# A change to a kernel

A Trainium2 kernel in Tile. Each change is traced through the code before it is run; then its result is given, and at the end why.

## The inputs

The reference program's inputs, by name, type and shape:

~~~text
L0_attn_x: float32 [2, 4096, 256]
L0_attn_sin: float32 [1024, 16]
L0_attn_cos: float32 [1024, 16]
L0_attn_decay: float32 [16, 2, 1]
L0_attn_Wq: float32 [256, 256]
L0_attn_Wv: float32 [256, 256]
L0_attn_Wo: float32 [256, 256]
L0_attn_Wg: float32 [256, 256]
L0_attn_ln_g: float32 [256]
L0_attn_ln_b: float32 [256]
L0_ffn_gate_W: float32 [256, 8]
L0_ffn_W1: float32 [8, 256, 512]
L0_ffn_b1: float32 [8, 512]
L0_ffn_W2: float32 [8, 512, 256]
L0_ffn_b2: float32 [8, 256]
~~~

## The kernel

This version passes the check below.

~~~python
from contextlib import ExitStack
import concourse.bass as bass
import concourse.tile as tile
from concourse import mybir
from concourse.bass import ds, ts
from concourse.masks import make_identity
from concourse._compat import with_exitstack
FP = mybir.dt.float32
I32 = mybir.dt.int32
AF = mybir.ActivationFunctionType
ALU = mybir.AluOpType
AX = mybir.AxisListType
P = 128
TB = 512
NT = TB // P
SL = 256
EPS = 1e-5
FEW = 5
FIRST = 3
LAG = 1
ENG = mybir.EngineType
IN_ORDER = {ENG.PE, ENG.DVE, ENG.Activation, ENG.SP}
SYNC = mybir.DependencyInfo(mybir.DependencyClass.Sync, mybir.DependencyReason.DATA)
GROUPS = (12, 4)
@with_exitstack
def kernel_body(
    ctx: ExitStack,
    tc: tile.TileContext,
    x: bass.AP,
    decay: bass.AP,
    wqT: bass.AP,
    wvT: bass.AP,
    wgT: bass.AP,
    woT: bass.AP,
    ln_g: bass.AP,
    ln_b: bass.AP,
    gate_w: bass.AP,
    w1: bass.AP,
    b1: bass.AP,
    w2: bass.AP,
    b2: bass.AP,
    out: bass.AP,
):
    nc = tc.nc
    B, L, D = x.shape
    H = decay.shape[0]
    E, _, F = w1.shape
    NC = D // P
    NF = F // P
    NB = B * L // TB
    BPS = L // TB
    DH = D // H
    assert sum(GROUPS) == NB
    xb = x.rearrange("b (n t p) d -> (b n) p t d", t=NT, p=P)
    ob = out.rearrange("b (n t p) d -> (b n) p t d", t=NT, p=P)
    const = ctx.enter_context(tc.tile_pool(name="const", bufs=1))
    ctx.enter_context(tc.manual_schedule(engines=IN_ORDER))
    work = ctx.enter_context(tc.tile_pool(name="work", bufs=2))
    small = ctx.enter_context(tc.tile_pool(name="small", bufs=2))
    slot = ctx.enter_context(tc.tile_pool(name="slot", bufs=2))
    ROW = D + 8
    KEPT = NC * F + D + NF + 1
    dram = ctx.enter_context(tc.tile_pool(name="dram", bufs=1, space=bass.MemoryType.DRAM))
    ps_a = ctx.enter_context(tc.tile_pool(name="ps_a", bufs=3, space=bass.MemoryType.PSUM))
    ps_y = ctx.enter_context(tc.tile_pool(name="ps_y", bufs=2, space=bass.MemoryType.PSUM))
    ps_s = ctx.enter_context(tc.tile_pool(name="ps_s", bufs=3, space=bass.MemoryType.PSUM))
    lam_col = const.tile([P, NC], FP, tag="lam_col", name="lam_col")
    x_tiles = {}
    WIDE = 5
    wide_done = []
    def wide_tile(name):
        wide_done.append(False)
        t = work.tile([P, NT, D], FP, tag="x", name=name, bufs=WIDE)
        return t, len(wide_done) - 1
    def wide_is_free():
        return wide_done[-WIDE]
    def load_x(i):
        t, k = wide_tile(f"x_{i}")
        nc.sync.dma_start(out=t, in_=xb[i])
        x_tiles[i] = t, k
    def load_square(name, w):
        t = const.tile([P, NC, D], FP, tag=name, name=name)
        nc.sync.dma_start(out=t, in_=w.rearrange("(c p) o -> p c o", p=P))
        return t
    load_x(0)
    lam_row = const.tile([1, H], FP, tag="lam_row", name="lam_row")
    nc.sync.dma_start(out=lam_row, in_=decay[:, 1, :].rearrange("h x -> x h"))
    wv_sb = load_square("wv_sb", wvT)
    wg_sb = load_square("wg_sb", wgT)
    wq_sb = load_square("wq_sb", wqT)
    lng_sb = const.tile([P, NC], FP, tag="lng", name="lng_sb")
    nc.sync.dma_start(out=lng_sb, in_=ln_g)
    lnb_sb = const.tile([P, NC], FP, tag="lnb", name="lnb_sb")
    nc.sync.dma_start(out=lnb_sb, in_=ln_b)
    wo_sb = load_square("wo_sb", woT)
    gw_sb = const.tile([P, NC, E], FP, tag="gw", name="gw_sb")
    nc.sync.dma_start(out=gw_sb, in_=gate_w.rearrange("(c p) e -> p c e", p=P))
    ident = const.tile([P, P], FP, tag="ident", name="ident")
    make_identity(nc, ident)
    ones = const.tile([P, P], FP, tag="ones", name="ones")
    nc.vector.memset(ones, 1.0)
    tri = const.tile([P, P], FP, tag="tri", name="tri")
    nc.gpsimd.memset(tri, 0.0)
    nc.gpsimd.affine_select(
        out=tri, in_=tri, compare_op=ALU.is_gt, fill=-1.0, base=0,
        pattern=[[1, P]], channel_multiplier=-1,
    )
    lam_ch = const.tile([1, H, DH], FP, tag="lam_ch", name="lam_ch")
    nc.vector.tensor_copy(lam_ch, lam_row.unsqueeze(2).broadcast_to([1, H, DH]))
    eps_sb = const.tile([P, 1], FP, tag="eps", name="eps_sb")
    nc.vector.memset(eps_sb, EPS)
    half_neg = const.tile([P, NT, 1], FP, tag="half_neg", name="half_neg")
    nc.vector.memset(half_neg, -0.5)
    rank_sb = const.tile([P, NT, E], FP, tag="rank", name="rank_sb")
    for e in range(E):
        nc.vector.memset(rank_sb[:, :, e : e + 1], float(E - e))
    within = const.tile([P, E, NT + 1], FP, tag="within", name="within")
    nc.vector.memset(within, 1.0)
    nc.vector.memset(within[:, :, 0:1], 0.0)
    takes = []
    for k in range(2):
        takes.append(const.tile([P, E, NT + 1], FP, tag=f"take_{k}", name=f"take_{k}"))
        nc.vector.memset(takes[k][:, :, NT:], 0.0)
    load_x(1)
    load_x(2)
    kept = const.tile([P, E, KEPT], FP, tag="kept", name="kept")
    w2_sb = const.tile([P, E, NF, D], FP, tag="w2_sb", name="w2_sb")
    for e in range(E):
        nc.vector.memset(kept[:, e, KEPT - 1 :], float(E - e))
    def keep(e, after):
        dma = nc.sync.dma_start(
            out=w2_sb[:, e, :, :], in_=w2[e].rearrange("(c p) d -> p c d", p=P)
        )
        if after is not None:
            tc.add_manual_dep(dma.ins, after, SYNC, reason="not all at once")
        at = 0
        for src, n in (
            (w1[e].rearrange("(c p) f -> p c f", p=P), NC),
            (b2[e : e + 1].partition_broadcast(P), 1),
            (b1[:, ts(e, NF)].unsqueeze(1), 1),
        ):
            size = n * src.shape[-1]
            nc.sync.dma_start(
                out=kept[:, e, at : at + size].rearrange("p (c f) -> p c f", c=n), in_=src
            )
            at += size
    MAXS = 21
    m_tab = const.tile([1, MAXS, E], FP, tag="m_tab", name="m_tab")
    nc.gpsimd.iota(m_tab, [[1, MAXS], [0, E]], base=0, channel_multiplier=0,
                   allow_small_or_imprecise_dtypes=True)
    row_tab = const.tile([1, 2, MAXS, E], FP, tag="row_tab", name="row_tab")
    nc.gpsimd.iota(row_tab[:, 1], [[0, MAXS], [1, E]], base=0, channel_multiplier=0,
                   allow_small_or_imprecise_dtypes=True)
    m_rows = const.tile([1, 4, E], FP, tag="m_rows", name="m_rows")
    nc.vector.tensor_scalar_mul(m_rows, m_tab[:, :4, :], float(SL))
    NONE = 2 * TB * max(GROUPS)
    zeros = const.tile([P, 1, D], FP, tag="zeros", name="zeros")
    nc.gpsimd.memset(zeros, 0.0)
    none = const.tile([P, 2 * E - 1, ROW - D], FP, tag="none", name="none")
    nc.gpsimd.iota(none, [[P, 2 * E - 1], [0, ROW - D]], base=NONE, channel_multiplier=1,
                   allow_small_or_imprecise_dtypes=True)
    nc.gpsimd.memset(none[:, :, 1:2], 0.0)
    def put_none(rows, k, n):
        rows = rows.rearrange("(n p) d -> p n d", p=P)
        return (
            nc.gpsimd.dma_start(out=rows[:, :, :D], in_=zeros.broadcast_to([P, n, D])),
            nc.gpsimd.dma_start(out=rows[:, :, D:], in_=none[:, k : k + n, :]),
        )
    no_rows = dram.tile([E * P, ROW], FP, tag="no_rows", name="no_rows")
    number = const.tile([P, NT, ROW - D], FP, tag="number", name="number")
    nc.gpsimd.iota(number, [[2 * P, NT], [0, ROW - D]], base=0, channel_multiplier=2,
                   allow_small_or_imprecise_dtypes=True)
    class Group:
        def __init__(self, k, n_blocks):
            self.k, self.n_blocks = k, n_blocks
            self.full = max(0, 4 * n_blocks - 7)
            self.rest = 8 * n_blocks + 7 - 2 * self.full
            assert self.rest <= MAXS
            self.cap = n_blocks * TB + P
            self.dump = E * self.cap
            rows = self.dump + (E - 1) * P
            self.xs = dram.tile([rows, ROW], FP, tag=f"xs_{k}", name=f"xs_{k}")
            self.ys = dram.tile(
                [NONE + (2 * E - 1) * P, D], FP, tag=f"ys_{k}", name=f"ys_{k}"
            )
            self.first = const.tile([P, E], FP, tag=f"first_{k}", name=f"first_{k}")
            nc.gpsimd.iota(self.first, [[self.cap, E]], base=0, channel_multiplier=0,
                           allow_small_or_imprecise_dtypes=True)
            self.base = self.first
            self.taken = const.tile([1, E], FP, tag=f"taken_{k}", name=f"taken_{k}")
            nc.vector.memset(self.taken, 0.0)
            self.filled = []
            self.stored = []
            self.dumps = const.tile([1, MAXS, 1], FP, tag=f"dumps_{k}", name=f"dumps_{k}")
            nc.vector.tensor_scalar(
                self.dumps, m_tab[:, :, 0:1], float(E - 1 - self.rest), 0.0, ALU.add, ALU.max
            )
            nc.vector.tensor_scalar(
                self.dumps, self.dumps, float(P), float(self.dump), ALU.mult, ALU.add
            )
            self.off = const.tile([1, MAXS, E], FP, tag=f"off_{k}", name=f"off_{k}")
            nc.vector.scalar_tensor_tensor(
                self.off, m_tab, float(P), self.dumps.broadcast_to([1, MAXS, E]),
                ALU.mult, ALU.subtract,
            )
        def put(self, dma, filled=None):
            key = f"xs_{self.k}"
            tc.declare_no_dep(dma.ins, group=key, reason="rows of their own")
            tc.add_to_no_dep_group(key, dma.ins)
            (self.filled if filled is None else filled).append(dma.ins.name)
        def put_none(self, row, e):
            self.put(nc.gpsimd.dma_start(out=self.xs[ds(row, P), :], in_=no_rows[ts(e, P), :]))
        def get(self, dma, writers):
            tc.add_to_no_dep_group(f"xs_{self.k}", dma.ins)
            for name in writers:
                tc.add_manual_dep(dma.ins, name, SYNC, reason="rows written before")
        def store(self, dma):
            key = f"ys_{self.k}"
            tc.declare_no_dep(dma.ins, group=key, reason="rows of their own")
            tc.add_to_no_dep_group(key, dma.ins)
            self.stored.append(dma.ins.name)
    groups = [Group(k, n) for k, n in enumerate(GROUPS)]
    def put_nones(after):
        for dma in put_none(no_rows, 0, E):
            tc.add_manual_dep(dma.ins, after, SYNC, reason="weights come first")
        for gr in groups:
            for dma in put_none(gr.xs[gr.dump :, :], E, E - 1):
                tc.add_manual_dep(dma.ins, after, SYNC, reason="weights come first")
                gr.put(dma)
    place = {}
    for gr in groups:
        for j in range(gr.n_blocks):
            place[len(place)] = (gr, j)
    def rstd_of(var, name, last=False):
        n = var.shape[1]
        r = small.tile([P, n, 1], FP, tag="rstd", name=f"rstd_{name}", bufs=6)
        if last:
            nc.scalar.activation(r, var, AF.Sqrt, bias=eps_sb)
            nc.vector.reciprocal(r, r)
            return r
        nc.vector.tensor_scalar_add(r, var, EPS)
        nc.gpsimd.tensor_tensor(r, r, half_neg[:, :n, :], ALU.pow)
        return r
    def row_stats(src, name):
        mv = small.tile([P, NT, 2], FP, tag="mv", name=f"mv_{name}")
        for t in range(NT):
            st = small.tile([P, 6], FP, tag="bnst", name=f"bnst_{name}_{t}", bufs=4)
            nc.vector.bn_stats(st, src(t))
            nc.vector.bn_aggr(mv[:, t, :], st)
        return mv
    def normalise(dst, src, mv, r, name):
        less = small.tile([P, 2, 1], FP, tag="less2", name=f"less_{name}")
        nc.vector.scalar_tensor_tensor(
            less, mv[:, 2:, 0:1], -1.0, r[:, 2:, :], ALU.mult, ALU.mult
        )
        for t in range(2):
            nc.vector.tensor_scalar(
                dst[:, t, :], src(t), mv[:, t, 0:1], r[:, t, :], ALU.subtract, ALU.mult
            )
        for t in range(2, NT):
            nc.scalar.activation(
                dst[:, t, :], src(t), AF.Identity, bias=less[:, t - 2, :], scale=r[:, t, :]
            )
    def columns_of(src, dst, name):
        for c in range(NC):
            pt = ps_a.tile([P, TB], FP, tag="pa", name=f"pt_{name}_{c}")
            for t in range(NT):
                nc.tensor.transpose(pt[:, ts(t, P)], src[:, t, ts(c, P)], ident)
            nc.scalar.copy(dst[:, c, :], pt)
    def project(w, xT, o, name):
        ps = ps_a.tile([P, TB], FP, tag="pa", name=name)
        for c in range(NC):
            last = nc.tensor.matmul(
                ps, w[:, c, ts(o, P)], xT[:, c, :], start=(c == 0), stop=(c == NC - 1)
            )
        projected[0] = last.ins.name
        return ps
    projected = [None]
    states = {}
    x1s = {}
    slots = []
    def attention(i):
        x_t, x_k = x_tiles.pop(i)
        xT = work.tile([P, NC, TB], FP, tag="xT", name=f"xT_{i}", bufs=1)
        columns_of(x_t, xT, f"x_{i}")
        yield
        state = work.tile([P, NC, TB], FP, tag="state", name=f"state_{i}")
        for o in range(NC):
            v_ps = project(wv_sb, xT, o, f"v_{i}_{o}")
            first = i % BPS == 0
            nc.vector.tensor_tensor_scan(
                state[:, o, :],
                lam_col[:, o : o + 1].broadcast_to([P, TB]),
                v_ps,
                0.0 if first else states[i - 1][:, o, TB - 1 : TB],
                ALU.mult,
                ALU.add,
            )
        states[i] = state
        yield
        gate = work.tile([P, NC, TB], FP, tag="gate", name=f"gate_{i}")
        for o in range(NC):
            g_ps = project(wg_sb, xT, o, f"g_{i}_{o}")
            nc.scalar.activation(gate[:, o, :], g_ps, AF.Tanh, scale=0.5)
            nc.vector.scalar_tensor_tensor(
                gate[:, o, :], gate[:, o, :], 1.0, g_ps, ALU.add, ALU.mult
            )
        yield
        y = work.tile([P, NC, TB], FP, tag="y", name=f"y_{i}", bufs=1)
        for o in range(NC):
            q_ps = project(wq_sb, xT, o, f"q_{i}_{o}")
            nc.vector.tensor_tensor(y[:, o, :], q_ps, state[:, o, :], ALU.mult)
        yield
        yn = work.tile([P, NT, D], FP, tag="y", name=f"yn_{i}", bufs=1)
        yt = []
        for t2 in range(NT // 2):
            pt = ps_y.tile([P, 2, D], FP, tag="py", name=f"yt_{i}_{t2}")
            for u in range(2):
                for c in range(NC):
                    nc.tensor.transpose(
                        pt[:, u, ts(c, P)], y[:, c, ts(2 * t2 + u, P)], ident
                    )
            yt.append(pt)
        mv = row_stats(lambda t: yt[t // 2][:, t % 2, :], f"y{i}")
        r = rstd_of(mv[:, :, 1:2], f"y{i}")
        yield
        normalise(yn, lambda t: yt[t // 2][:, t % 2, :], mv, r, f"y{i}")
        yield
        yg = work.tile([P, NC, TB], FP, tag="yg", name=f"yg_{i}", bufs=1)
        for c in range(NC):
            pt = ps_a.tile([P, TB], FP, tag="pa", name=f"yc_{i}_{c}")
            for t in range(NT):
                nc.tensor.transpose(pt[:, ts(t, P)], yn[:, t, ts(c, P)], ident)
            nc.scalar.activation(
                yg[:, c, :], pt, AF.Identity,
                bias=lnb_sb[:, c : c + 1], scale=lng_sb[:, c : c + 1],
            )
            nc.vector.tensor_tensor(yg[:, c, :], yg[:, c, :], gate[:, c, :], ALU.mult)
        yield
        rr = work.tile([P, NT, ROW], FP, tag="x1", name=f"x1_{i}", bufs=3)
        nc.vector.tensor_scalar_add(rr[:, :, D:], number, float(2 * TB * place[i][1]))
        for t2 in range(NT // 2):
            o_ps = ps_a.tile([P, 2, D], FP, tag="pa", name=f"ao_{i}_{t2}")
            for u in range(2):
                for c in range(NC):
                    nc.tensor.matmul(
                        o_ps[:, u, :], yg[:, c, ts(2 * t2 + u, P)], wo_sb[:, c, :],
                        start=(c == 0), stop=(c == NC - 1),
                    )
            nc.vector.tensor_tensor(
                rr[:, 2 * t2 : 2 * t2 + 2, :D], o_ps, x_t[:, 2 * t2 : 2 * t2 + 2, :], ALU.add
            )
        wide_done[x_k] = True
        x1 = rr
        mv = row_stats(lambda t: rr[:, t, :D], f"a{i}")
        r = rstd_of(mv[:, :, 1:2], f"a{i}")
        yield
        normalise(x1[:, :, :D], lambda t: rr[:, t, :D], mv, r, f"a{i}")
        x1s[i] = x1
        yield
        x1T = work.tile([P, NC, TB], FP, tag="x1T", name=f"x1T_{i}", bufs=1)
        columns_of(x1, x1T, f"x1_{i}")
        yield
        lg_ps = ps_y.tile([P, NT, E], FP, tag="py", name=f"lg_{i}")
        for t in range(NT):
            for c in range(NC):
                nc.tensor.matmul(
                    lg_ps[:, t, :], x1T[:, c, ts(t, P)], gw_sb[:, c, :],
                    start=(c == 0), stop=(c == NC - 1),
                )
        def stat(name):
            return small.tile([P, NT, 1], FP, tag=name, name=f"{name}_{i}")
        def row(name):
            return small.tile([P, NT, E], FP, tag=name, name=f"{name}_{i}")
        def wide(s):
            return s.broadcast_to([P, NT, E])
        m = stat("m")
        nc.vector.tensor_reduce(m, lg_ps, AX.X, ALU.max)
        less = small.tile([P, NT, E + 1], FP, tag="less_lg", name=f"less_lg_{i}")
        nc.vector.tensor_tensor(less[:, :, :E], lg_ps, wide(m), ALU.subtract)
        hot = small.tile([P, 2, NT, E], FP, tag="hot", name=f"hot_{i}")
        eq = row("eq")
        nc.vector.scalar_tensor_tensor(
            eq, less[:, :, :E], 0.0, rank_sb, ALU.is_equal, ALU.mult
        )
        first = x1[:, :, D + 1 : D + 2]
        nc.vector.tensor_reduce(first, eq, AX.X, ALU.max)
        nc.vector.tensor_tensor(hot[:, 0], eq, wide(first), ALU.is_equal)
        rest = row("rest")
        nc.vector.scalar_tensor_tensor(
            rest, hot[:, 0], -3.0e38, less[:, :, :E], ALU.mult, ALU.add
        )
        nc.vector.tensor_reduce(less[:, :, E:], rest, AX.X, ALU.max)
        g = small.tile([P, NT, E + 1], FP, tag="g", name=f"g_{i}")
        nc.scalar.activation(g, less, AF.Exp)
        eq2 = row("eq2")
        nc.vector.tensor_tensor(eq2, rest, wide(less[:, :, E:]), ALU.is_equal)
        nc.vector.tensor_tensor(eq2, eq2, rank_sb, ALU.mult)
        best = stat("best")
        nc.vector.tensor_reduce(best, eq2, AX.X, ALU.max)
        nc.vector.tensor_tensor(hot[:, 1], eq2, wide(best), ALU.is_equal)
        gr, j = place[i]
        taken = takes[i % 2]
        nc.vector.tensor_tensor(
            taken[:, :, :NT].rearrange("p e t -> p t e"), hot[:, 0], hot[:, 1], ALU.add
        )
        upto = small.tile([P, E * (NT + 1)], FP, tag="upto", name=f"upto_{i}")
        nc.vector.tensor_tensor_scan(
            upto, within.rearrange("p e t -> p (e t)"), taken.rearrange("p e t -> p (e t)"),
            0.0, ALU.mult, ALU.add,
        )
        den = stat("den")
        nc.vector.tensor_reduce(den, g[:, :, :E], AX.X, ALU.add)
        nc.vector.scalar_tensor_tensor(den, den, 1e-8, g[:, :, E:], ALU.mult, ALU.add)
        nc.vector.tensor_scalar_add(den, den, 1.0)
        nc.vector.reciprocal(den, den)
        second = x1[:, :, D + 3 : D + 4]
        nc.vector.tensor_tensor(second, g[:, :, E:], den, ALU.mult)
        nc.vector.tensor_tensor(x1[:, :, D + 2 : D + 3], den, second, ALU.subtract)
        yield
        n_ps = ps_y.tile([P, E, NT + 1], FP, tag="py", name=f"n_{i}")
        nc.tensor.matmul(n_ps, ones, upto, start=True, stop=False)
        nc.tensor.matmul(
            n_ps, tri, taken.rearrange("p e t -> p (e t)"), start=False, stop=True
        )
        at = row("at")
        nc.vector.tensor_tensor(
            at, n_ps[:, :, :NT].rearrange("p e t -> p t e"),
            gr.base.unsqueeze(1).broadcast_to([P, NT, E]), ALU.add,
        )
        base = small.tile([P, E], FP, tag=f"base", name=f"base_{i}")
        nc.vector.tensor_tensor(base, n_ps[:, :, NT], gr.base, ALU.add)
        gr.base = base
        nc.vector.tensor_tensor(
            hot, hot, at.unsqueeze(1).broadcast_to([P, 2, NT, E]), ALU.mult
        )
        pos = small.tile([P, 2, NT, 1], I32, tag="pos", name=f"pos_{i}", bufs=3)
        with nc.allow_low_precision(reason="row numbers are whole and below 2 ** 24"):
            nc.vector.tensor_reduce(
                pos.rearrange("p k t o -> p (k t) o"), hot.rearrange("p k t e -> p (k t) e"),
                AX.X, ALU.add,
            )
        filled = gr.filled
        def scatter(t):
            for k in range(2):
                dma = nc.gpsimd.indirect_dma_start(
                    out=gr.xs,
                    out_offset=bass.IndirectOffsetOnAxis(ap=pos[:, k, t, :], axis=0),
                    in_=x1s[i][:, t, :],
                    in_offset=None,
                )
                gr.put(dma, filled)
                if paced[0] is not None:
                    tc.add_manual_dep(dma.ins, paced[0], SYNC, reason="not all at once")
        to_scatter.extend((scatter, t) for t in range(NT))
        schedule(gr, j)
        if i < FIRST or j == gr.n_blocks - 1:
            scatter_all()
        yield
    fresh = [0]
    to_scatter = []
    paced = [None]
    def scatter_some():
        if to_scatter:
            scatter, t = to_scatter.pop(0)
            scatter(t)
    def scatter_all():
        paced[0] = None
        while to_scatter:
            scatter_some()
    def schedule(gr, j):
        n = max(0, 4 * (j + 1) - 7) - max(0, 4 * j - 7)
        plan_slots(gr, f"{gr.k}_{j}", n, False)
        fresh[0] = n
        if j == gr.n_blocks - 1:
            ends = small.tile([1, E], I32, tag="s_ends", name=f"ends_{gr.k}")
            nc.vector.tensor_copy(ends, gr.base[:1, :])
            for e in range(E):
                row = nc.values_load(
                    ends[:, e : e + 1], engines=[ENG.Pool],
                    min_val=e * gr.cap, max_val=(e + 1) * gr.cap - P,
                )
                gr.put_none(row, e)
            plan_slots(gr, f"{gr.k}_rest", gr.rest, True)
    def plan_slots(gr, name, n, rest):
        if n == 0:
            return
        size = P if rest else SL
        def vec(tag, dtype=FP):
            return small.tile([1, E], dtype, tag=f"s_{tag}", name=f"{tag}_{name}")
        def tab(tag):
            return small.tile([1, MAXS, E], FP, tag=f"s_{tag}", name=f"{tag}_{name}")[:, :n, :]
        def wide(v):
            return v.unsqueeze(1).broadcast_to([1, n, E])
        gone = vec("gone")
        nc.vector.scalar_tensor_tensor(
            gone, gr.taken, float(P), gr.first[:1, :], ALU.mult, ALU.add
        )
        rows = vec("rows", I32)
        nc.vector.scalar_tensor_tensor(
            rows, gr.base[:1, :], float(size - 1 if rest else 0), gone, ALU.add, ALU.subtract
        )
        full = vec("full", I32)
        nc.vector.tensor_single_scalar(
            full, rows, size.bit_length() - 1, ALU.logical_shift_right
        )
        upto = vec("upto")
        nc.vector.tensor_tensor_scan(upto, ones[:1, :E], full, 0.0, ALU.mult, ALU.add)
        below = vec("below")
        nc.vector.tensor_tensor(below, upto, full, ALU.subtract)
        got = tab("got")
        nc.vector.tensor_tensor(got, wide(below), m_tab[:, :n, :], ALU.is_le)
        past = tab("past")
        nc.vector.tensor_tensor(past, wide(upto), m_tab[:, :n, :], ALU.is_le)
        nc.vector.tensor_tensor(got, got, past, ALU.subtract)
        row = vec("row")
        nc.vector.scalar_tensor_tensor(row, below, -float(size), gone, ALU.mult, ALU.add)
        if not rest:
            took = vec("take")
            nc.vector.tensor_reduce(took, got.rearrange("x m e -> x e m"), AX.X, ALU.add)
            nc.vector.scalar_tensor_tensor(
                gr.taken, took, float(size // P), gr.taken, ALU.mult, ALU.add
            )
        off = gr.off if rest else m_rows
        nc.vector.tensor_tensor(row_tab[:, 0, :n, :], wide(row), off[:, :n, :], ALU.add)
        both = small.tile([1, 2, MAXS, E], FP, tag="s_both", name=f"both_{name}", bufs=1)[:, :, :n, :]
        nc.vector.tensor_tensor(
            both, row_tab[:, :, :n, :], got.unsqueeze(1).broadcast_to([1, 2, n, E]), ALU.mult
        )
        plan = small.tile([1, 2, MAXS, 1], I32, tag="s_plan", name=f"plan_{name}", bufs=5)
        with nc.allow_low_precision(reason="row and expert numbers"):
            nc.vector.tensor_reduce(plan[:, :, :n, :], both, AX.X, ALU.add)
        if rest:
            nc.vector.tensor_tensor(
                plan[:, 0, :n, :], plan[:, 0, :n, :], gr.dumps[:, :n, :], ALU.add
            )
        for m in range(n):
            slots.append((gr, f"{name}_{m}", plan, m, size, gr.filled))
        gr.filled = []
    def load_slot(s):
        gr, name, plan, m, size, writers = s
        row = nc.values_load(
            plan[0:1, 0, m, :], engines=[ENG.SP],
            min_val=0, max_val=gr.dump + (E - 1) * P - size,
        )
        xg = slot.tile([P, SL // P, ROW], FP, tag="xg", name=f"xg_{name}", bufs=4)
        xg = xg[:, : size // P, :]
        gr.get(
            nc.sync.dma_start(
                out=xg, in_=gr.xs[ds(row, size), :].rearrange("(p t) d -> p t d", p=P),
            ),
            writers,
        )
        return gr, name, plan, m, size, xg
    def slot_weights(s):
        gr, name, plan, m, size, xg = s
        e = nc.values_load(
            plan[0:1, 1, m, :], engines=[ENG.Activation], min_val=0, max_val=E - 1
        )
        w1_t = slot.tile([P, 1, NC * F], FP, tag="w1", name=f"w1_{name}", bufs=3)
        nc.scalar.copy(w1_t, kept[:, ds(e, 1), : NC * F])
        wb = slot.tile([P, 1, KEPT - NC * F], FP, tag="wb", name=f"wb_{name}", bufs=4)
        nc.scalar.copy(wb, kept[:, ds(e, 1), NC * F :])
        w1_t = w1_t[:, 0, :].rearrange("p (c f) -> p c f", c=NC)
        return gr, name, plan, m, size, xg, w1_t, wb[:, 0, :]
    def slot_columns(s):
        gr, name, plan, m, size, xg, w1_t, wb = s
        xgT = slot.tile([P, NC, SL], FP, tag="xgT", name=f"xgT_{name}")[:, :, :size]
        pt = ps_s.tile([P, NC, SL], FP, tag="ps", name=f"xt_{name}")[:, :, :size]
        for c in range(NC):
            for t in range(size // P):
                nc.tensor.transpose(pt[:, c, ts(t, P)], xg[:, t, ts(c, P)], ident)
        nc.scalar.copy(xgT, pt)
        return gr, name, plan, m, size, xg, xgT, w1_t, wb
    def slot_first(s):
        gr, name, plan, m, size, xg, xgT, w1_t, wb = s
        b1_t = wb[:, D : D + NF]
        hT = slot.tile([P, NF, SL], FP, tag="hT", name=f"hT_{name}")[:, :, :size]
        per = TB // size
        for f0 in range(0, NF, per):
            ph = ps_s.tile([P, per, size], FP, tag="ps", name=f"ph_{name}_{f0}")
            for u in range(per):
                for c in range(NC):
                    mm = nc.tensor.matmul(
                        ph[:, u, :], w1_t[:, c, ts(f0 + u, P)], xgT[:, c, :],
                        start=(c == 0), stop=(c == NC - 1),
                    )
            for u in range(per):
                f = f0 + u
                nc.scalar.activation(
                    hT[:, f, :], ph[:, u, :], AF.Relu, bias=b1_t[:, f : f + 1]
                )
        paced[0] = mm.ins.name
        return gr, name, plan, m, size, xg, hT, wb
    def slot_second(s):
        gr, name, plan, m, size, xg, hT, wb = s
        n_t = size // P
        b2_t = wb[:, :D].unsqueeze(1)
        e = nc.values_load(plan[0:1, 1, m, :], engines=[ENG.PE], min_val=0, max_val=E - 1)
        y = slot.tile([P, SL // P, D], FP, tag="ysl", name=f"ysl_{name}", bufs=4)[:, :n_t, :]
        po = ps_s.tile([P, SL // P, D], FP, tag="ps", name=f"po_{name}")[:, :n_t, :]
        for t in range(n_t):
            for f in range(NF):
                mm = nc.tensor.matmul(
                    po[:, t, :], hT[:, f, ts(t, P)], w2_sb[:, ds(e, 1), f, :],
                    start=(f == 0), stop=(f == NF - 1),
                )
        paced[0] = mm.ins.name
        weight = slot.tile([P, SL // P, 1], FP, tag="weight", name=f"weight_{name}")[:, :n_t, :]
        to = slot.tile([P, SL // P, 1], I32, tag="to", name=f"to_{name}", bufs=4)[:, :n_t, :]
        mine = wb[:, D + NF :]
        nc.vector.scalar_tensor_tensor(
            to, xg[:, :, D + 1 : D + 2], mine, xg[:, :, D : D + 1], ALU.is_equal, ALU.add
        )
        nc.vector.scalar_tensor_tensor(
            weight, xg[:, :, D + 1 : D + 2], mine, xg[:, :, D + 2 : D + 3],
            ALU.is_equal, ALU.mult,
        )
        nc.vector.tensor_tensor(weight, weight, xg[:, :, D + 3 : D + 4], ALU.add)
        nc.vector.tensor_tensor(y, po, b2_t.broadcast_to([P, n_t, D]), ALU.add)
        for t in range(n_t):
            nc.vector.scalar_tensor_tensor(
                y[:, t, :], y[:, t, :], weight[:, t, :], xg[:, t, :D], ALU.mult, ALU.add
            )
        return gr, size, to, y
    def store_slot(s):
        gr, size, to, y = s
        for t in range(size // P):
            gr.store(nc.gpsimd.indirect_dma_start(
                out=gr.ys,
                out_offset=bass.IndirectOffsetOnAxis(ap=to[:, t, :], axis=0),
                in_=y[:, t, :],
                in_offset=None,
            ))
        left[gr.k] -= size // P
        if left[gr.k] == 0:
            to_load.extend((i, h) for i in place if place[i][0] is gr for h in range(HT))
    HT = NT // 2
    def load_sum(i, h):
        gr, j = place[i]
        if wide_is_free():
            y2, k = wide_tile(f"y2_{i}_{h}")
            y2 = y2.rearrange("p (t k) d -> p t k d", k=2)
        else:
            y2, k = work.tile([P, NT, ROW], FP, tag="x1", name=f"y2_{i}_{h}", bufs=3), None
            y2 = y2.rearrange("p t d -> p (t d)")[:, : NT * D]
            y2 = y2.rearrange("p (t k d) -> p t k d", k=2, d=D)
        dma = nc.sync.dma_start(
            out=y2,
            in_=gr.ys[ts(2 * j + h, TB), :].rearrange("(t p k) d -> p t k d", t=HT, p=P),
        )
        for name in gr.stored:
            tc.add_manual_dep(dma.ins, name, SYNC, reason="rows stored before")
        to_weigh.extend((i, h, t, y2, k) for t in range(HT))
        came.extend([clock[0]] * HT)
    def weigh(i, h, t, y2, k):
        if t == 0:
            stats[i, h] = small.tile([P, HT, 2], FP, tag="mvf", name=f"mvf_{i}_{h}", bufs=WIDE + 1)
        z = y2[:, t, 0, :]
        nc.vector.tensor_tensor(z, z, y2[:, t, 1, :], ALU.add)
        st = small.tile([P, 6], FP, tag="bnst", name=f"bnst_f{i}_{h}_{t}", bufs=4)
        nc.vector.bn_stats(st, z)
        nc.vector.bn_aggr(stats[i, h][:, t, :], st)
        if t == HT - 1:
            to_scale.append((i, h, y2, k))
    def scale_of(i, h, y2, k):
        r = rstd_of(stats[i, h][:, :, 1:2], f"f{i}_{h}", not any(left.values()))
        to_less.append((i, h, y2, k, r))
    def less_of(i, h, y2, k, r):
        less = small.tile([P, HT, 1], FP, tag="less", name=f"less_{i}_{h}", bufs=3)
        nc.vector.scalar_tensor_tensor(
            less, stats[i, h][:, :, 0:1], -1.0, r, ALU.mult, ALU.mult
        )
        to_end.append((i, h, y2, k, r, less))
    def end(i, h, y2, k, r, less):
        for t in range(HT):
            z = y2[:, t, 0, :]
            nc.scalar.activation(z, z, AF.Identity, bias=less[:, t, :], scale=r[:, t, :])
        to_write.append((i, h, y2, k))
    def write_out():
        for k in written:
            wide_done[k] = True
        written.clear()
        for i, h, y2, k in to_write:
            nc.sync.dma_start(out=ob[i][:, ts(h, HT), :], in_=y2[:, :, 0, :])
            if k is not None:
                written.append(k)
        to_write.clear()
    loaded, ready, turned, hidden, out_of = [], [], [], [], []
    to_load, to_weigh, to_scale, to_less = [], [], [], []
    to_end, to_write, written = [], [], []
    stats = {}
    left = {gr.k: 2 * gr.full + gr.rest for gr in groups}
    turn = [0]
    clock = [0]
    came = []
    WAY = 4
    debt = [0.0]
    def load_ahead():
        while slots and len(loaded) + len(ready) + len(turned) < 3:
            if to_scatter and len(slots) <= fresh[0]:
                if loaded or ready or turned:
                    break
                scatter_all()
            loaded.append(load_slot(slots.pop(0)))
    def turn_ahead():
        if not turned:
            weights_ahead()
        if ready and not turned:
            turned.append(slot_columns(ready.pop(0)))
    def weights_ahead():
        if loaded and not ready:
            ready.append(slot_weights(loaded.pop(0)))
    def combining():
        return to_load or to_weigh or to_scale or to_less or to_end or to_write
    def some_combining(n):
        write_out()
        while to_end:
            end(*to_end.pop(0))
        parts = list(to_less)
        to_less.clear()
        for k in range(n):
            if to_load and len(to_weigh) <= 2 * HT and wide_is_free():
                load_sum(*to_load.pop(0))
            elif to_weigh and came[0] + WAY <= clock[0]:
                came.pop(0)
                weigh(*to_weigh.pop(0))
            else:
                debt[0] += n - k
                break
        for part in parts:
            less_of(*part)
        while to_scale:
            scale_of(*to_scale.pop(0))
    def half():
        turn[0] ^= 1
        done, size = 0, P
        if turn[0] or not hidden:
            load_ahead()
            turn_ahead()
            if turned:
                size = done = turned[0][4]
                weights_ahead()
                hidden.append(slot_first(turned.pop(0)))
        if not done and (len(hidden) == 2 or (hidden and not turned and not slots)):
            size = done = hidden[0][4]
            out_of.append(slot_second(hidden.pop(0)))
        elif out_of:
            store_slot(out_of.pop(0))
        if done and not turn[0]:
            scatter_some()
        load_ahead()
        turn_ahead()
        if not any(left.values()):
            return done
        todo = 3 * len(to_load) + len(to_weigh)
        debt[0] += todo * size / (P * max(1, 2 * sum(left.values()) - 8))
        clock[0] += size // P
        due = int(debt[0])
        debt[0] -= due
        some_combining(due)
        return done
    steps = {i: attention(i) for i in range(NB)}
    next(steps[0])
    lam_flat = lam_ch.rearrange("x h d -> x (h d)")
    lam_ps = ps_a.tile([P, TB], FP, tag="pa", name="lam_ps")
    for c in range(NC):
        nc.tensor.transpose(lam_ps[:, c : c + 1], lam_flat[:, ts(c, P)], ident[:1, :1])
    nc.vector.tensor_copy(lam_col, lam_ps[:, :NC])
    to_keep = list(range(E))
    for i in range(NB + 2):
        now = sum(s[4] for s in slots + loaded) + sum(s[4] for s in ready + turned)
        now = 2 * min(5 * SL, now - SL * LAG * (i > FEW))
        def fill(parts):
            nonlocal now
            if to_keep:
                keep(to_keep.pop(0), projected[0])
            load_ahead()
            done, part = 0, now / parts
            while now > 0 and done < part:
                size = half() or SL
                done += size
                now -= size
        older, old, new, after = (
            steps[j] if 0 <= j < NB else iter(()) for j in (i - 2, i - 1, i, i + 1)
        )
        next(old, None)
        next(new, None)
        next(older, None)
        next(old, None)
        if i > FEW:
            fill(8)
        next(new, None)
        next(older, None)
        if i > FEW:
            fill(7)
        next(old, None)
        fill(6)
        next(new, None)
        if i == 0:
            nc.vector.tensor_scalar_mul(lng_sb, lng_sb, 0.5)
            nc.vector.tensor_scalar_mul(lnb_sb, lnb_sb, 0.5)
        if i == 1:
            put_nones(projected[0])
        fill(5)
        next(old, None)
        if 0 < i < NB - 2:
            load_x(i + 2)
        next(after, None)
        next(older, None)
        fill(4)
        next(old, None)
        fill(3)
        fill(2)
        fill(1)
    while half() or out_of:
        pass
    spare = 3
    while combining():
        while to_load and (wide_is_free() or spare > 0):
            spare -= not wide_is_free()
            load_sum(*to_load.pop(0))
        parts = list(to_less)
        to_less.clear()
        for _ in range(min(HT, len(to_weigh))):
            weigh(*to_weigh.pop(0))
        while to_scale:
            scale_of(*to_scale.pop(0))
        for part in parts:
            less_of(*part)
        while to_end:
            end(*to_end.pop(0))
        write_out()
def kernel(**inputs):
    import numpy as _np
    import concourse.bacc as _bacc
    import concourse.tile as _tile
    from concourse import mybir as _mybir
    from concourse.bass_utils import run_bass_kernel_spmd as _run
    a = {name[3:]: _np.asarray(v) for name, v in inputs.items()}
    def columns(v):
        return v.reshape(-1, P).T
    laid = {
        "x": a["attn_x"],
        "decay": a["attn_decay"],
        "wqT": a["attn_Wq"].T,
        "wvT": a["attn_Wv"].T,
        "wgT": a["attn_Wg"].T,
        "woT": a["attn_Wo"].T,
        "ln_g": columns(a["attn_ln_g"]),
        "ln_b": columns(a["attn_ln_b"]),
        "gate_w": a["ffn_gate_W"],
        "w1": a["ffn_W1"],
        "b1": columns(a["ffn_b1"]),
        "w2": a["ffn_W2"],
        "b2": a["ffn_b2"],
    }
    nc = _bacc.Bacc("TRN2", target_bir_lowering=False, num_devices=1)
    arrays, args = {}, []
    for name, v in laid.items():
        v = _np.ascontiguousarray(v)
        arrays[f"in_{name}_dram"] = v
        args.append(nc.dram_tensor(f"in_{name}_dram", v.shape, _mybir.dt.from_np(v.dtype), kind="ExternalInput").ap())
    args.append(nc.dram_tensor("out_0_dram", laid["x"].shape, _mybir.dt.float32, kind="ExternalOutput").ap())
    with _tile.TileContext(nc) as tc:
        kernel_body(tc, *args)
    r = _run(nc, [arrays], core_ids=[0])
    return r.results[0]["out_0_dram"]
~~~

## The check

Each version is built for the chip and then run in the instruction-level simulator with its race detector on. The run must end, and the outputs must be finite and agree with the reference within bounds. A version can fail by a data race, a semaphore race, a deadlock, NaN or inf, wrong values, a read of memory that it has not written, or a refusal by the build. The simulator fills memory that was never written with NaN and refuses most reads of bytes that still belong to an earlier tile. Tile gives a tile its slot at its first write; tiles of one tag take their slots in the order in which the code first writes them, while other ready work may be reordered; a deadlock over slots is found when the kernel is built.

## Change 1, to the kernel above

~~~diff
--- before.py
+++ after.py
@@ -70,13 +70,13 @@
     wide_done = []
     def wide_tile(name):
         wide_done.append(False)
-        t = work.tile([P, NT, D], FP, tag="x", name=name, bufs=WIDE)
+        t = work.tile([P, NT, D + E], FP, tag="x", name=name, bufs=WIDE)
         return t, len(wide_done) - 1
     def wide_is_free():
         return wide_done[-WIDE]
     def load_x(i):
         t, k = wide_tile(f"x_{i}")
-        nc.sync.dma_start(out=t, in_=xb[i])
+        nc.sync.dma_start(out=t[:, :, :D], in_=xb[i])
         x_tiles[i] = t, k
     def load_square(name, w):
         t = const.tile([P, NC, D], FP, tag=name, name=name)
@@ -92,9 +92,33 @@
     nc.sync.dma_start(out=lng_sb, in_=ln_g)
     lnb_sb = const.tile([P, NC], FP, tag="lnb", name="lnb_sb")
     nc.sync.dma_start(out=lnb_sb, in_=ln_b)
-    wo_sb = load_square("wo_sb", woT)
     gw_sb = const.tile([P, NC, E], FP, tag="gw", name="gw_sb")
     nc.sync.dma_start(out=gw_sb, in_=gate_w.rearrange("(c p) e -> p c e", p=P))
+    wo_sb = const.tile([P, NC, D + E], FP, tag="wo_sb", name="wo_sb")
+    nc.sync.dma_start(out=wo_sb[:, :, :D], in_=woT.rearrange("(c p) o -> p c o", p=P))
+    gw_sum = const.tile([P, 1, E], FP, tag="gw_sum", name="gw_sum")
+    def route_weights():
+        pt = ps_a.tile([P, NC, NC, P], FP, tag="pa", name="wo_turned")
+        for c in range(NC):
+            for o in range(NC):
+                nc.tensor.transpose(pt[:, o, c, :], wo_sb[:, c, ts(o, P)], ident)
+        turned = work.tile([P, NC, NC, P], FP, tag="yg", name="wo_back", bufs=1)
+        nc.scalar.copy(turned, pt)
+        yield
+        ps = ps_a.tile([P, NC + 1, E], FP, tag="pa", name="wo_gw")
+        for c in range(NC):
+            for o in range(NC):
+                nc.tensor.matmul(
+                    ps[:, c, :], turned[:, o, c, :], gw_sb[:, o, :],
+                    start=(o == 0), stop=(o == NC - 1),
+                )
+        for o in range(NC):
+            nc.tensor.matmul(
+                ps[:, NC, :], ones, gw_sb[:, o, :], start=(o == 0), stop=(o == NC - 1)
+            )
+        nc.vector.tensor_copy(wo_sb[:, :, D:], ps[:, :NC, :])
+        nc.vector.tensor_copy(gw_sum, ps[:, NC:, :])
+        yield
     ident = const.tile([P, P], FP, tag="ident", name="ident")
     make_identity(nc, ident)
     ones = const.tile([P, P], FP, tag="ones", name="ones")
@@ -284,6 +308,14 @@
         xT = work.tile([P, NC, TB], FP, tag="xT", name=f"xT_{i}", bufs=1)
         columns_of(x_t, xT, f"x_{i}")
         yield
+        lg_ps = ps_y.tile([P, NT, E], FP, tag="py", name=f"lg_{i}")
+        for t in range(NT):
+            for c in range(NC):
+                nc.tensor.matmul(
+                    lg_ps[:, t, :], xT[:, c, ts(t, P)], gw_sb[:, c, :],
+                    start=(c == 0), stop=(c == NC - 1),
+                )
+        nc.scalar.copy(x_t[:, :, D:], lg_ps)
         state = work.tile([P, NC, TB], FP, tag="state", name=f"state_{i}")
         for o in range(NC):
             v_ps = project(wv_sb, xT, o, f"v_{i}_{o}")
@@ -338,18 +370,14 @@
             nc.vector.tensor_tensor(yg[:, c, :], yg[:, c, :], gate[:, c, :], ALU.mult)
         yield
         rr = work.tile([P, NT, ROW], FP, tag="x1", name=f"x1_{i}", bufs=3)
-        nc.vector.tensor_scalar_add(rr[:, :, D:], number, float(2 * TB * place[i][1]))
-        for t2 in range(NT // 2):
-            o_ps = ps_a.tile([P, 2, D], FP, tag="pa", name=f"ao_{i}_{t2}")
-            for u in range(2):
-                for c in range(NC):
-                    nc.tensor.matmul(
-                        o_ps[:, u, :], yg[:, c, ts(2 * t2 + u, P)], wo_sb[:, c, :],
-                        start=(c == 0), stop=(c == NC - 1),
-                    )
-            nc.vector.tensor_tensor(
-                rr[:, 2 * t2 : 2 * t2 + 2, :D], o_ps, x_t[:, 2 * t2 : 2 * t2 + 2, :], ALU.add
-            )
+        for t in range(NT):
+            o_ps = ps_a.tile([P, D + E], FP, tag="pa", name=f"ao_{i}_{t}")
+            for c in range(NC):
+                nc.tensor.matmul(
+                    o_ps, yg[:, c, ts(t, P)], wo_sb[:, c, :],
+                    start=(c == 0), stop=(c == NC - 1),
+                )
+            nc.vector.tensor_tensor(rr[:, t, :], o_ps, x_t[:, t, :], ALU.add)
         wide_done[x_k] = True
         x1 = rr
         mv = row_stats(lambda t: rr[:, t, :D], f"a{i}")
@@ -358,26 +386,22 @@
         normalise(x1[:, :, :D], lambda t: rr[:, t, :D], mv, r, f"a{i}")
         x1s[i] = x1
         yield
-        x1T = work.tile([P, NC, TB], FP, tag="x1T", name=f"x1T_{i}", bufs=1)
-        columns_of(x1, x1T, f"x1_{i}")
-        yield
-        lg_ps = ps_y.tile([P, NT, E], FP, tag="py", name=f"lg_{i}")
-        for t in range(NT):
-            for c in range(NC):
-                nc.tensor.matmul(
-                    lg_ps[:, t, :], x1T[:, c, ts(t, P)], gw_sb[:, c, :],
-                    start=(c == 0), stop=(c == NC - 1),
-                )
         def stat(name):
             return small.tile([P, NT, 1], FP, tag=name, name=f"{name}_{i}")
         def row(name):
             return small.tile([P, NT, E], FP, tag=name, name=f"{name}_{i}")
         def wide(s):
             return s.broadcast_to([P, NT, E])
+        lg = row("lg")
+        nc.vector.tensor_tensor(
+            lg, wide(mv[:, :, 0:1]), gw_sum.broadcast_to([P, NT, E]), ALU.mult
+        )
+        nc.vector.tensor_tensor(lg, x1[:, :, D:], lg, ALU.subtract)
+        nc.vector.tensor_scalar_add(x1[:, :, D:], number, float(2 * TB * place[i][1]))
         m = stat("m")
-        nc.vector.tensor_reduce(m, lg_ps, AX.X, ALU.max)
+        nc.vector.tensor_reduce(m, lg, AX.X, ALU.max)
         less = small.tile([P, NT, E + 1], FP, tag="less_lg", name=f"less_lg_{i}")
-        nc.vector.tensor_tensor(less[:, :, :E], lg_ps, wide(m), ALU.subtract)
+        nc.vector.tensor_tensor(less[:, :, :E], lg, wide(m), ALU.subtract)
         hot = small.tile([P, 2, NT, E], FP, tag="hot", name=f"hot_{i}")
         eq = row("eq")
         nc.vector.scalar_tensor_tensor(
@@ -392,7 +416,8 @@
         )
         nc.vector.tensor_reduce(less[:, :, E:], rest, AX.X, ALU.max)
         g = small.tile([P, NT, E + 1], FP, tag="g", name=f"g_{i}")
-        nc.scalar.activation(g, less, AF.Exp)
+        nc.vector.tensor_tensor(g, less, r.broadcast_to([P, NT, E + 1]), ALU.mult)
+        nc.scalar.activation(g, g, AF.Exp)
         eq2 = row("eq2")
         nc.vector.tensor_tensor(eq2, rest, wide(less[:, :, E:]), ALU.is_equal)
         nc.vector.tensor_tensor(eq2, eq2, rank_sb, ALU.mult)
@@ -640,7 +665,7 @@
         gr, j = place[i]
         if wide_is_free():
             y2, k = wide_tile(f"y2_{i}_{h}")
-            y2 = y2.rearrange("p (t k) d -> p t k d", k=2)
+            y2 = y2[:, :, :D].rearrange("p (t k) d -> p t k d", k=2)
         else:
             y2, k = work.tile([P, NT, ROW], FP, tag="x1", name=f"y2_{i}_{h}", bufs=3), None
             y2 = y2.rearrange("p t d -> p (t d)")[:, : NT * D]
@@ -767,6 +792,7 @@
     for c in range(NC):
         nc.tensor.transpose(lam_ps[:, c : c + 1], lam_flat[:, ts(c, P)], ident[:1, :1])
     nc.vector.tensor_copy(lam_col, lam_ps[:, :NC])
+    weights = route_weights()
     to_keep = list(range(E))
     for i in range(NB + 2):
         now = sum(s[4] for s in slots + loaded) + sum(s[4] for s in ready + turned)
@@ -786,7 +812,6 @@
         )
         next(old, None)
         next(new, None)
-        next(older, None)
         next(old, None)
         if i > FEW:
             fill(8)
@@ -796,6 +821,7 @@
             fill(7)
         next(old, None)
         fill(6)
+        next(weights, None)
         next(new, None)
         if i == 0:
             nc.vector.tensor_scalar_mul(lng_sb, lng_sb, 0.5)
@@ -807,8 +833,8 @@
         if 0 < i < NB - 2:
             load_x(i + 2)
         next(after, None)
-        next(older, None)
         fill(4)
+        next(old, None)
         next(old, None)
         fill(3)
         fill(2)
~~~

### Trace

1. Hunks in diff order.
   - `wide_tile`: tag "x" widens from D to D + E columns; `load_x` writes `t[:, :, :D]`.
   - Constants: `wo_sb` becomes [P, NC, D+E], new `gw_sum`. New generator `route_weights` uses two "pa" PSUM tiles and one tile `turned` of tag "yg" (bufs=1).
   - `attention`, second stage: new `lg_ps` of tag "py" (`ps_y`, bufs=2), copied by ScalarE to `x_t[:, :, D:]`.
   - Output projection: four "pa" tiles [P, D+E], added to `x_t` over the full row.
   - Routing stage: `x1T` and one yield go; `lg` is formed from `x1[:, :, D:]`, `mv` and `gw_sum`; `number` is written afterwards.
   - `g` is scaled by `r` before Exp.
   - `load_sum`: the wide tile is viewed through `[:, :, :D]`.
   - Main loop: `weights` is created and advanced after `fill(6)`, two `next(older)` go, one `next(old)` is added.

2. Sizes. `self.rest = 8 * n_blocks + 7 - 2 * self.full` carries 7 = E - 1, so E = 8 = ROW - D. A PSUM tile [P, 2, D] filling a 2 KiB bank gives D = 256, NC = 2. `o_ps` is 264 fp32 = 1056 B, inside one bank; `wo_turned` is 512 fp32, exactly one bank. `rr[:, t, :]`, `o_ps` and `x_t[:, t, :]` are all 264 wide. In SBUF the "x" tag grows by 5*4*8*4 = 640 B and `x1T` gives back 4096 B. Space closes.

3. Stages of one block now: 1 columns, 2 `lg_ps` and scan, 3 gate, 4 y, 5 `yt` and statistics, 6 normalise, 7 `yg`, 8 `rr`, 9 normalise x1, 10 routing, 11 scatter. Calls: one as `after`, three as `new`, six as `old`, one as `older`, eleven in all. The count closes. In trip i the order begins old 5, new 2, old 6, new 3, older 11, old 7, weights, new 4, old 8, after 1, old 9, old 10.

4. Algebra. (rr - mean)·gw equals rr·gw - mean * colsum(gw). `ones` against `gw_sb` yields the column sums, and `turned` yields wo·gw. The scale `r` is positive, so the maxima keep their order, and it is applied before Exp. `eq2` compares unscaled `less` with unscaled `rest`, which is consistent. `number` overwrites the logit columns after `lg` has read them. Values close.

5. New columns. Is `wo_sb[:, :, D:]` written before it is read? The copy is in the second `next(weights)`, trip 1, before `fill(5)`; the first reader is stage 8 of block 0, after `fill(5)`. It is. `x_t[:, :, D:]` is written in stage 2 and read in stage 8. Closed.

6. Tag "yg", bufs=1. `turned` is written in trip 0 and read by `wo_gw` in trip 1, yet `yg_0` is first written in stage 7, earlier in trip 1. Does that lock? ScalarE's write of `yg_0` waits for the `wo_gw` matmuls. TensorE reaches them after the `yc_0_0` and `yc_0_1` transposes, which need no `yg_0`. The third "pa" slot comes from `g_1_1`, whose ScalarE and VectorE readers precede stage 7. Trip 1 has no slots planned, so `fill(6)` adds no TensorE work. That place alone has no cycle.

7. Tag "py", bufs=2. Who holds both slots when the new `lg_ps` is written? Trip 1 starts with old 5: `pt = ps_y.tile(... name=f"yt_{i}_{t2}")` for t2 = 0, 1, so `yt_0_0` and `yt_0_1` take both slots. Their last readers are in stage 6: `nc.vector.tensor_scalar(dst[:, t, :], src(t), ...)` for t = 0, 1, and the ScalarE Identity for t = 2, 3. The ScalarE reads also need the VectorE product `less`, itself issued in stage 6. Next comes new 2, for block 1, and its first TensorE instruction writes `lg_1` into "py".

8. Can `lg_1` get a slot? It needs one `yt_0_*` tile released.
   - `yt_0_0` waits for VectorE's stage 6 `tensor_scalar`.
   - `yt_0_1` waits for ScalarE's stage 6 activation, which waits for VectorE's `less`.
   - `IN_ORDER` holds PE, DVE and Activation, so VectorE must first pass block 1's stage 2 instructions, issued between old 5 and old 6. These include `nc.vector.tensor_tensor_scan(state[:, o, :], ..., v_ps, ...)`.
   - That scan reads `v_1_0`, made by `project(wv_sb, xT, 0, ...)`, which stands after the `lg_1` matmuls on TensorE.

   The chain is `lg_1` (TensorE) → stage 6 normalise of block 0 (VectorE) → scan of `v_1_0` (VectorE) → `v_1_0` matmul (TensorE) → `lg_1`. It is a cycle.

9. Does anything break it? Reordering is barred on these engines. ScalarE also stalls at `nc.scalar.copy(x_t[:, :, D:], lg_ps)`, before its own stage 6 reads. A third slot is absent, since `ps_y` has bufs=2. TensorE's 64-deep window does not help: the Trainium skill says only LDWEIGHTS is pulled ahead, while MATMULs stay in program order. In trip 0 block 0 has no old block, so `lg_0` finds free slots; the first meeting is trip 1, and it does not depend on timing. Before the change the stage 2 run used only "pa", and "py" logits were written in the routing stage, called after old 6. The cycle is therefore new.

10. Remaining places. `mv` (bufs=2) and `r` (bufs=6) now live from stage 8 to stage 10 of the same trip. No other `mv` allocation falls between them; the `rstd` allocations of `fill(4)` are few. In `load_sum` the wide destination no longer merges t, k and d, so the DMA needs the four dimensions p, t, k, d, where other transfers merge to three. The printed lines do not state a limit, and the Trainium skill does not say where the builder's limit lies, so this stays a possible refusal only.

11. Weighing. The "py" cycle in trip 1 is certain on every schedule that keeps the engines' order, and slot deadlocks are found at build. The four-dimension DMA is a lesser possibility and would be a refusal while the code is traced. Values, space and the "yg" reuse close. The forecast is a deadlock, with `lg_1` waiting for a `ps_y` slot that only a later VectorE instruction can release.

Verdict before the run: it deadlocks (chance of passing: 4 in 100).

### Result

The version deadlocked.

~~~text
DeadlockException: Deadlock detected!
Tile lg_1_313 (needed by I-314, InstMatmult from kernel.py::314) is waiting for a slot of tag 'py' of pool 'ps_y' (bufs=2); all of that tag's slots are held by yt_0_0_287, yt_0_1_292.
If the tiles on a line above must be live at the same time, raise bufs= for their tag or give some of them another tag.
  line 891, in kernel: with _tile.TileContext(nc) as tc:
~~~

## Trying a fix

Step 8 of the trace found it: `lg_1_313`, needed by I-314, waits for `yt_0_0_287` or `yt_0_1_292`, which fill `py` (bufs=2). One repair is to supply a slot whose earlier readers are already issued; `pa` does, and keeps the logits in stage 2.

~~~diff
--- before.py
+++ after.py
@@ -309,5 +309,5 @@
         columns_of(x_t, xT, f"x_{i}")
         yield
-        lg_ps = ps_y.tile([P, NT, E], FP, tag="py", name=f"lg_{i}")
+        lg_ps = ps_a.tile([P, NT, E], FP, tag="pa", name=f"lg_{i}")
         for t in range(NT):
             for c in range(NC):
~~~

Every `pa` tile older than `lg_1` has its readers issued earlier, so the cycle goes. `ps_a` keeps three banks. In trip 1 `yc_0_0` and `yc_0_1` may hold two of them while `yg_0` waits for `turned`, but `wo_gw` still takes the third. Risks left are the four-dimension DMA in `load_sum`, which tracing evidently passed, and rounding in the reworked logits that could change an expert choice. Chance of passing: 84 in 100.

The patched version was refused by the build.

~~~text
ValueError: Unable to balance aps with more than 3 dims for APs y2_0_0_9180 and ys_0_163 with shapes [128, 4, 1, 256] and [128, 2, 2, 256]; aps [[1056, 128], [264, 4], [1, 1], [1, 256]] and [[512, 128], [65536, 2], [256, 2], [1, 256]]
  Generated at kernel.py:673
  line 891, in kernel: with _tile.TileContext(nc) as tc:
~~~

### A second try, on top of the first

The slot deadlock is gone; its cure let the build reach a second fault that it had hidden. The message names the load of `y2_0_0_9180` from `ys_0_163` in `load_sum`. Change 1 made the wide view `y2[:, :, :D]`, whose rows lie 264 apart, since D + E = 256 + 8. Its t and k merge into [264, 4] but cannot merge with d, while the `ys` side keeps steps 65536 for t and 256 for k. The `ys` side then needs p, t, k, d: four, over the limit of 3. A repair has to let k and d merge on both sides. The `x1` branch already does: it flattens each partition, takes NT * D elements and views them densely. The wide branch can do likewise, because the tile's 1056 elements hold the 1024 needed. `load_x`, the `wo_sb` load and the output store need three dimensions at most.

~~~diff
--- before.py
+++ after.py
@@ -666,5 +666,6 @@
         if wide_is_free():
             y2, k = wide_tile(f"y2_{i}_{h}")
-            y2 = y2[:, :, :D].rearrange("p (t k) d -> p t k d", k=2)
+            y2 = y2.rearrange("p t d -> p (t d)")[:, : NT * D]
+            y2 = y2.rearrange("p (t k d) -> p t k d", k=2, d=D)
         else:
             y2, k = work.tile([P, NT, ROW], FP, tag="x1", name=f"y2_{i}_{h}", bufs=3), None
~~~

The load becomes p with [512, 2] and [1, 512] in SBUF against p, [65536, 2] and [1, 512] in DRAM, three dimensions on both sides. The shape stays [P, HT, 2, D], so `weigh`, `end` and `write_out` need no change, and no space is added. The 32 elements past NT * D are never read through this view. What remains unproved is the numeric effect of the reworked logits near ties between experts, and any fault only a full run shows. Chance of passing: 86 in 100.

The patched version passed the check.

The run confirms both patches together: no slot cycle, no refused transfer, values in bounds; the patched version was not run on a chip. It cures both faults and keeps the change; the logits now compete for the three `pa` slots. Moving the first `next(new, None)` below the second `next(old, None)` is another, untested place for the first. The second try says that a repair has to let k and d merge on both sides. That is too strict: one transfer for each t would leave p, k and d, which is three dimensions.

## Why change 1 failed

The deciding rule comes from `IN_ORDER` and the fixed slot count: on engines held to program order, a tile may wait only for readers that can run without work queued behind its own first write. Before the change, stage 2 used only "pa", and the logits took "py" in a later `older` call, after the second `next(old)`.

The second rule comes from the refusal: once the two sides of a transfer are merged and balanced against each other, neither may have more than three dimensions.

On a chip. The build stops while the instructions are being ordered, so no program exists and nothing reaches a chip.

The trace in hindsight. The forecast of a deadlock was right, and steps 7 and 8 decided it. Step 2 assumed that [P, 2, D] fills a bank, where fitting only bounds D by 256. The shapes in the second message bear out D = 256; the cycle did not need it.

Step 10 left the four-dimension DMA as a possible refusal, and step 11 weighed it as the lesser possibility. It was a real second fault, hidden by the deadlock. Step 11 placed it while the code is traced, which is false. Both messages point at `with _tile.TileContext(nc) as tc:` and not at the call of `kernel_body`, so the refusal came on leaving that block, and it showed only once the slot deadlock was gone.

Step 6's finding on the "yg" reuse is borne out: the patched version keeps that reuse and the place of `next(weights, None)`, and passes.

To carry over. When a new tile is put into a stage of interleaved, in-order work, list the tiles of that tag live at its first write. Check that enough of them can be released without the new write or work queued behind it, counting both data dependencies and the order of the engines. When a tile's rows are widened, count again the dimensions of every DMA that views it.
